# A change to a kernel

A Trainium2 kernel in raw Bass. Each change is traced through the code before it is run; then its result is given, and at the end why.

## The kernel

This version passes the check below. Parts that the changes do not touch are left out, as marked.

~~~python
import math
from contextlib import ExitStack
import concourse.bass as bass
from concourse import mybir
ALU = mybir.AluOpType
ACT = mybir.ActivationFunctionType
F32 = mybir.dt.float32
F32R = mybir.dt.float32r
BF16 = mybir.dt.bfloat16
I32 = mybir.dt.int32
X = mybir.AxisListType.X
P = 128
QMAX = 127.0
S_MIN = 1e-8
ROUND = 1.5 * 2.0**23
def split_dims(x_shape, gate_shape):
    B, H, L = x_shape
    F = gate_shape[0]
    return dict(
        B=B, H=H, L=L, F=F,
        C=L // P,
        TILES=B * H // P,
        FC=-(-F // P),
        KROW=L + P,
    )
# ... lines 26 to 35 left out
def long_filters(nc, d, log_dt, C, log_A_real, A_imag, D, lengths, k_rev, ident, ones, identb, rounder, mask):
    H, B, L, NC = d["H"], d["B"], d["L"], d["C"]
    N = log_A_real.shape[1]
    H2 = H // 2
    R = 32
    Q = L // R
    assert N == 64 and 2 * N == P and Q == R
    with ExitStack() as ctx:
        def sb(name, shape, dt=F32):
            return ctx.enter_context(nc.sbuf_tensor(name, shape, dt))
        def sem(name):
            return ctx.enter_context(nc.semaphore(name))
# ... lines 48 to 55 left out
        cols = sb("cols", [P, 4, H2])
# ... lines 57 to 74 left out
        ps_cols = ctx.enter_context(nc.psum_tensor("ps_cols", [P, 4, H2], F32))
        HB = 512 // R
        ps_k = [ctx.enter_context(nc.psum_tensor(f"ps_k{b}", [R, HB, R], F32)) for b in range(H // HB)]
# ... lines 78 to 94 left out
        def _(sp):
            sp.dma_start(logs[:, 0:P], log_A_real.rearrange("(a b) n -> a (b n)", b=2)).then_inc(loaded, 16)
            sp.dma_start(logs[:, P:P + 2], log_dt.rearrange("(a b) -> a b", b=2)).then_inc(loaded, 16)
            sp.dma_start(a_im[:], A_imag.rearrange("(a b) n -> a (b n)", b=2)).then_inc(loaded, 16)
            sp.dma_start(c_in[:], C.rearrange("(a b) n two -> a (b n) two", b=2)).then_inc(loaded, 16)
            sp.dma_start(d_row[:], D.rearrange("(a h) -> a h", a=1)).then_inc(d_loaded, 16)
            sp.dma_start(len_i[:], lengths.rearrange("(a b) -> a b", a=1).to_broadcast([P, B])).then_inc(len_loaded, 16)
            sp.wait_ge(consts_ready, 1)
            sp.dma_start(k_rev[:, L:L + P], zeros[:]).then_inc(k_stored, 16)
            sp.wait_ge(k_copied, len(ps_k))
            for hp in range(2):
                sp.dma_start(k_rev[hp:H:2, 0:L].rearrange("a (q r) -> q a r", r=R), k_sb[:, hp]).then_inc(k_stored, 16)
            sp.wait_ge(k_stored, 48)
        @block.gpsimd
        def _(pool):
            pool.memset(ident[:], 0.0).then_inc(const_step, 1)
            pool.memset(last_one[:], 0.0).then_inc(const_step, 1)
            pool.memset(d_rows[:], 0.0)
            pool.memset(zeros[:], 0.0)
            pool.memset(ones[:], 1.0)
            pool.memset(rounder[:], ROUND)
            pool.iota(power_i[:, 0, :], [[-R, R]], base=R * (Q - 1), channel_multiplier=0)
            pool.iota(power_i[:, 1, :], [[-1, R]], base=R - 1, channel_multiplier=0)
            pool.iota(place_i[:], [[P, NC]], base=P - 1, channel_multiplier=-1)
            pool.wait_ge(const_step, 2)
            pool.affine_select(out=ident[:], in_=ident[:], compare_op=ALU.not_equal, fill=1.0, base=0,
                               pattern=[[-1, P]], channel_multiplier=1).then_inc(const_step, 1)
            pool.affine_select(out=last_one[:], in_=last_one[:], compare_op=ALU.not_equal, fill=1.0,
                               base=-(R - 1), pattern=[[1, R]], channel_multiplier=0).then_inc(const_step, 1)
            pool.wait_ge(const_step, 3)
            pool.tensor_copy(identb[:], ident[:]).then_inc(consts_ready, 1)
        @block.vector
        def _(dve):
            def tick(ins):
                count[0] += 1
                ins.then_inc(dve_step, 1)
                dve.wait_ge(dve_step, count[0])
            dve.wait_ge(loaded, 64)
# ... lines 133 to 228 left out
            for b in range(len(ps_k)):
                dve.wait_ge(k_done, b + 1)
                first = b // 2 * HB
                dve.tensor_copy(k_sb[:, b % 2, first:first + HB, :], ps_k[b][:]).then_inc(k_copied, 1)
        @block.scalar
        def _(act):
            act.wait_ge(dve_step, reached["half"])
            act.activation(small[:, 10, :], small[:, 3, :], ACT.Sin).then_inc(act_small, 1)
            act.activation(small[:, 11, :], small[:, 3, :], ACT.Sin, scale=0.5).then_inc(act_small, 1)
            act.activation(small[:, 5, :], small[:, 1, :], ACT.Tanh, scale=0.5).then_inc(act_small, 1)
            flat = "p k h r -> p (k h r)"
            act.wait_ge(dve_step, reached["decay"])
            act.activation(decay[:].rearrange(flat), decay[:].rearrange(flat), ACT.Exp).then_inc(act_big, 1)
            act.wait_ge(dve_step, reached["phase"])
            act.activation(sine[:].rearrange(flat), phase[:].rearrange(flat), ACT.Sin).then_inc(act_big, 1)
            act.activation(cosine[:].rearrange(flat), phase[:].rearrange(flat), ACT.Sin, scale=0.5).then_inc(act_big, 1)
        @block.tensor
        def _(pe):
            pe.wait_ge(consts_ready, 1)
            pe.wait_ge(dve_step, reached["small"])
            for k, src in enumerate((1, 2, 14, 15)):
                last = pe.transpose(ps_cols[:, k, :], small[:, src, :], ident[0:H2, 0:H2])
            last.then_inc(cols_done, 1)
            pe.wait_ge(dve_step, reached["tables"])
            for b in range(len(ps_k)):
                hp, first = b % 2, b // 2 * HB
                rows = slice(N * hp, N * hp + N)
                pe.matmul(ps_k[b][:], last_one[:], d_rows[0:1, hp, first:first + HB, :], start=True, stop=False,
                          skip_group_check=True).then_inc(d_added, 1)
                pe.wait_ge(d_added, b + 1)
                for j in range(HB):
                    pe.matmul(ps_k[b][:, j, :], high_re[rows, first + j, :], cosine[rows, 1, first + j, :],
                              start=False, stop=False, skip_group_check=True)
                    last = pe.matmul(ps_k[b][:, j, :], high_im[rows, first + j, :], sine[rows, 1, first + j, :],
                                     start=False, stop=True, skip_group_check=True)
                last.then_inc(k_done, 1)
def convolve_and_pack(nc, d, x, w_gate, w_up, w_down, k_rev, xq_dram, s_dram, ident, ones, identb, rounder, mask,
                      wgu, wd, sx_all):
    B, H, L, F, NC, TILES, FC, KROW = (d[k] for k in ("B", "H", "L", "F", "C", "TILES", "FC", "KROW"))
    GU_ITERS = FC
    DOWN_TILES = L // P
    DOWN_FIRST = GU_ITERS
    WEIGHT_ITERS = GU_ITERS + DOWN_TILES
    GU_UNITS = 2 * GU_ITERS
    BATCHES = -(-FC // NC)
    assert WEIGHT_ITERS <= TILES and BATCHES == 3 and F % 64 == 0 and FC % 2 == 0
    with ExitStack() as ctx:
        def sb(name, shape, dt=F32):
            return ctx.enter_context(nc.sbuf_tensor(name, shape, dt))
        def psum(name, shape, dt=F32):
            return ctx.enter_context(nc.psum_tensor(name, shape, dt))
        def sem(name):
            return ctx.enter_context(nc.semaphore(name))
        w_f32 = sb("w_f32", [P, 2 * F])
        w_int = sb("w_int", [P, F], BF16)
        w_inv = sb("w_inv", [P, 2, 2])
        w_max = sb("w_max", [P, 2])
        w_s = sb("w_s", [P, 2])
        s_cols = sb("s_cols", [P, GU_UNITS + DOWN_TILES])
        s_rows = sb("s_rows", [GU_UNITS + DOWN_TILES, P])
# ... lines 289 to 303 left out
        ps_w = [psum(f"ps_w{j}", [P, NC, P], BF16) for j in range(2)]
        ps_m = psum("ps_m", [P, P])
# ... lines 306 to 308 left out
        w_loaded = [sem(f"w_loaded{j}") for j in range(4)]
        down_loaded = [sem(f"down_loaded{j}") for j in range(2)]
# ... lines 311 to 325 left out
        w_step = sem("w_step")
        w_inv_ready = sem("w_inv_ready")
        w_rounded = sem("w_rounded")
        w_int_ready = sem("w_int_ready")
        w_turned = sem("w_turned")
        w_placed = sem("w_placed")
        s_turned = sem("s_turned")
        s_copied = sem("s_copied")
        s_stored = sem("s_stored")
        def row_of(i):
            return min(P * i, F - P) if isinstance(i, int) else P * i
        stage = ["gu"]
        def gate_stage(i):
            return i < GU_ITERS if isinstance(i, int) else stage[0] == "gu"
        def has(i, end):
            return not isinstance(i, int) or i < end
        def slot(par, u):
            return slice((2 * par + u) * L, (2 * par + u + 1) * L)
        def down_cols(k):
            return slice(k * L, min(F, (k + 1) * L))
        def pieces(i, k):
            return 2 * i + k if gate_stage(i) else BATCHES * i + (GU_UNITS - BATCHES * DOWN_FIRST) + k
        def run(eng, body, between=lambda: None):
            body(0, 0)
            body(1, 1)
            stage[0] = "gu"
            with eng.Fori(2, GU_ITERS - 5, 2) as i:
                body(i, 0)
                body(i + 1, 1)
            for i in range(GU_ITERS - 4, GU_ITERS):
                body(i, i % 2)
            between()
            stage[0] = "down"
            with eng.Fori(DOWN_FIRST, WEIGHT_ITERS - 3, 2) as i:
                body(i, 0)
                body(i + 1, 1)
            for i in range(WEIGHT_ITERS - 2, TILES):
                body(i, i % 2)
        block = ctx.enter_context(nc.Block())
        @block.sync
        def _(sp):
            def load_t(i, hh):
                src = bass.AP(tensor=k_rev.tensor, offset=(2 * i + hh) * KROW, ap=[[1, P], [1, L]])
                sp.dma_start(t_raw[:, hh, :], src).then_inc(t_loaded[hh], 16)
            def load_x(i):
                for hh in range(2):
                    sp.dma_start(x_rows[hh * B:(hh + 1) * B, :],
                                 x[:, bass.ds(2 * i + hh, 1), :].squeeze(1)).then_inc(x_loaded, 16)
            def load_gu(i, par, u):
                sp.dma_start(w_f32[:, slot(par, u)], (w_gate, w_up)[u][bass.ds(row_of(i), P), :]).then_inc(
                    w_loaded[2 * par + u], 16)
            def load_down(i, par):
                sp.dma_start(w_f32[:, par * F:(par + 1) * F],
                             w_down[bass.ds((i - DOWN_FIRST) * P, P), :]).then_inc(down_loaded[par], 16)
            load_t(0, 0)
            load_x(0)
            load_t(0, 1)
            for i in range(2):
                for u in range(2):
                    load_gu(i, i, u)
# ... lines 386 to 389 left out
                load_t(1, hh)
            def body(i, par):
                if gate_stage(i):
                    if has(i, GU_ITERS - 2):
                        sp.wait_ge(w_int_ready, pieces(i, 0) + 1)
                        load_gu(i + 2, par, 0)
                elif has(i, WEIGHT_ITERS - 2):
                    sp.wait_ge(w_int_ready, pieces(i, BATCHES))
                    load_down(i + 2, par)
                if has(i, TILES - 2):
                    sp.wait_ge(x_turned, 2 * i + 4)
                    load_x(i + 2)
                    sp.wait_ge(t_lo_done, 2 * i + 3)
                    load_t(i + 2, 0)
                if gate_stage(i) and has(i, GU_ITERS - 2):
                    sp.wait_ge(w_int_ready, pieces(i, 1) + 1)
                    load_gu(i + 2, par, 1)
                if isinstance(i, int) and i == GU_ITERS - 1:
                    sp.wait_ge(w_int_ready, GU_UNITS - 1)
                    load_down(DOWN_FIRST, 0)
                    sp.wait_ge(w_int_ready, GU_UNITS)
                    load_down(DOWN_FIRST + 1, 1)
                if not isinstance(i, int) or i >= 1:
                    store_xq(i - 1)
                if has(i, TILES - 2):
                    sp.wait_ge(t_lo_done, 2 * i + 4)
                    load_t(i + 2, 1)
                if isinstance(i, int) and i == TILES - 1:
                    store_scales(1)
                    store_xq(i)
            def store_xq(i):
                sp.wait_ge(xq_ready, i + 1)
                sp.dma_start(xq_dram[bass.ds(i, 1), :, :].squeeze(0), xq[:].rearrange("p c t -> p (c t)")).then_inc(xq_stored, 16)
            def store_scales(part):
                sp.wait_ge(s_copied, part + 1)
                full = FC - 1
                if part == 0:
                    for g in range(2):
                        sp.dma_start(s_dram[g, 0:full * P].rearrange("(t p) -> t p", p=P),
                                     s_rows[g * FC:g * FC + full, :]).then_inc(s_stored, 16)
                        sp.dma_start(s_dram[g, full * P:F].rearrange("(a p) -> a p", a=1),
                                     s_rows[g * FC + full:(g + 1) * FC, P - (F - full * P):P]).then_inc(s_stored, 16)
                    sp.wait_ge(s_stored, 64)
                else:
                    sp.dma_start(s_dram[2, 0:L].rearrange("(t p) -> t p", p=P),
                                 s_rows[0:DOWN_TILES, :]).then_inc(s_stored, 16)
                    sp.wait_ge(s_stored, 80)
            run(sp, body, lambda: store_scales(0))
            sp.wait_ge(xq_stored, 16 * TILES)
        @block.gpsimd
        def _(pool):
            def split_t(i, hh):
                pool.wait_ge(t_hi_done, 2 * i + hh + 1)
                pool.tensor_tensor(t_lo[:, hh, :], t_raw[:, hh, :], t_hi[:, hh, :].bitcast(F32),
                                   ALU.subtract).then_inc(t_lo_done, 1)
            def unround(i, par, k, turned):
                if gate_stage(i):
                    pool.wait_ge(w_rounded, 2 * i + k + 1)
                    src, out = w_f32[:, slot(par, k)][:, ::-1], w_int[:, k * L:(k + 1) * L]
                else:
                    pool.wait_ge(w_rounded, i + GU_UNITS - DOWN_FIRST + 1)
                    cols = down_cols(k)
                    src, out = w_f32[:, par * F + cols.start:par * F + cols.stop], w_int[:, cols]
                if turned is not None:
                    pool.wait_ge(w_turned, turned)
                pool.tensor_tensor(out, src, rounder[:].to_broadcast([P, out.shape[1]]),
                                   ALU.subtract).then_inc(w_int_ready, 1)
            unround(0, 0, 0, None)
            split_t(0, 0)
            split_t(0, 1)
            def body(i, par):
                if has(i, TILES - 1):
                    split_t(i + 1, 0)
                if gate_stage(i):
                    unround(i, par, 1, pieces(i, 1) - 1 if not isinstance(i, int) or i >= 1 else None)
                elif has(i, WEIGHT_ITERS - 1):
                    unround(i + 1, 1 - par, 0, pieces(i, 0) + 1)
                if has(i, TILES - 1):
                    split_t(i + 1, 1)
                if gate_stage(i):
                    if has(i, GU_ITERS - 1):
                        unround(i + 1, 1 - par, 0, pieces(i, 0) + 1)
                elif has(i, WEIGHT_ITERS - 1):
                    unround(i + 1, 1 - par, 1, pieces(i, 1) + 1)
                    unround(i + 1, 1 - par, 2, pieces(i, 2) + 1)
            def first_down():
                for k in range(BATCHES):
                    unround(DOWN_FIRST, 0, k, GU_UNITS)
            run(pool, body, first_down)
        @block.scalar
        def _(act):
            def t_high(i, hh):
                act.wait_ge(t_loaded[hh], 16 * i + 16)
                if not isinstance(i, int) or i >= 1:
                    act.wait_ge(conv_done, 2 * i + hh - 1)
                act.activation(t_hi[:, hh, :], t_raw[:, hh, :], ACT.Copy).then_inc(t_hi_done, 1)
            def u_high(i, hh):
                act.wait_ge(x_turned, 2 * i + hh + 1)
                if not isinstance(i, int) or i >= 1:
                    act.wait_ge(conv_done, 2 * i + hh - 1)
                act.activation(u_hi[:, hh, :], ps_x[hh][:], ACT.Copy).then_inc(u_hi_done, 1)
            def round_gu(i, par, u):
                act.wait_ge(w_inv_ready, i + 1)
                cols = slot(par, u)
                act.activation(w_f32[:, cols], w_f32[:, cols], ACT.Copy, scale=w_inv[:, par, u:u + 1],
                               bias=ROUND).then_inc(w_rounded, 1)
            def round_down(i, par):
                act.wait_ge(w_inv_ready, i + 1)
                cols = slice(par * F, (par + 1) * F)
                act.activation(w_f32[:, cols], w_f32[:, cols], ACT.Copy, scale=w_inv[:, par, 0:1],
                               bias=ROUND).then_inc(w_rounded, 1)
            def place_w(i, par, k):
                act.wait_ge(w_turned, pieces(i, k) + 1)
                if gate_stage(i):
                    dst = wgu[:, :, bass.ds(row_of(i) + k * F, P)]
                    act.activation(dst, ps_w[k][:], ACT.Copy).then_inc(w_placed, 1)
                    return
                bank = ps_w[(BATCHES * par + k) % 2]
                cols = bass.ds((i - DOWN_FIRST) * P, P)
                whole = min(NC, F // P - NC * k)
                last = act.activation(wd[:, NC * k:NC * k + whole, cols], bank[:, 0:whole, :], ACT.Copy)
                if k == BATCHES - 1:
                    half = F % P
                    last = act.activation(wd[0:half, FC - 1, cols], bank[0:half, whole, :], ACT.Copy)
                last.then_inc(w_placed, 1)
            round_gu(0, 0, 0)
# ... lines 516 to 519 left out
            round_gu(0, 0, 1)
            def body(i, par):
                if gate_stage(i):
                    if not isinstance(i, int) or i >= 1:
                        place_w(i - 1, 1 - par, 1)
                elif has(i, WEIGHT_ITERS - 1):
                    round_down(i + 1, 1 - par)
                if has(i, TILES - 1):
                    u_high(i + 1, 0)
                    t_high(i + 1, 0)
                if gate_stage(i):
                    if has(i, GU_ITERS - 1):
                        round_gu(i + 1, 1 - par, 0)
                elif has(i, WEIGHT_ITERS):
                    place_w(i, par, 0)
                    place_w(i, par, 1)
                if gate_stage(i):
                    place_w(i, par, 0)
                if has(i, TILES - 1):
                    u_high(i + 1, 1)
                    t_high(i + 1, 1)
                if gate_stage(i):
                    if has(i, GU_ITERS - 1):
                        round_gu(i + 1, 1 - par, 1)
                elif has(i, WEIGHT_ITERS):
                    place_w(i, par, 2)
                if isinstance(i, int) and i == WEIGHT_ITERS - 1:
                    act.wait_ge(s_stored, 64)
                    act.wait_ge(s_turned, 2)
                    act.activation(s_rows[0:DOWN_TILES, :], ps_m[0:DOWN_TILES, :], ACT.Copy).then_inc(s_copied, 1)
            def first_down():
                place_w(GU_ITERS - 1, (GU_ITERS - 1) % 2, 1)
                act.wait_ge(s_turned, 1)
                act.activation(s_rows[0:GU_UNITS, :], ps_m[0:GU_UNITS, :], ACT.Copy).then_inc(s_copied, 1)
                round_down(DOWN_FIRST, 0)
            run(act, body, first_down)
        @block.vector
        def _(dve):
            def scale_w(i, par):
                n = 2 if gate_stage(i) else 1
                if gate_stage(i):
                    for u in range(2):
                        dve.wait_ge(w_loaded[2 * par + u], 8 * i - 8 * par + 16)
                        ins = dve.tensor_reduce(w_max[:, u:u + 1], w_f32[:, slot(par, u)], X, ALU.max,
                                                apply_absolute_value=True)
                else:
                    dve.wait_ge(down_loaded[par], 8 * (i - DOWN_FIRST) - 8 * par + 16)
                    ins = dve.tensor_reduce(w_max[:, 0:1], w_f32[:, par * F:(par + 1) * F], X, ALU.max,
                                            apply_absolute_value=True)
                ins.then_inc(w_step, 1)
                dve.wait_ge(w_step, 3 * i + 1)
                dve.tensor_scalar(w_s[:, 0:n], w_max[:, 0:n], 1.0 / QMAX, S_MIN, ALU.mult, ALU.max).then_inc(w_step, 1)
                dve.wait_ge(w_step, 3 * i + 2)
                if not isinstance(i, int) or i >= 2:
                    rounded = 2 * i - 2 if gate_stage(i) or (isinstance(i, int) and i < DOWN_FIRST + 2) else i + GU_UNITS - DOWN_FIRST - 1
                    if isinstance(i, int) and i >= DOWN_FIRST:
                        rounded = GU_UNITS if i < DOWN_FIRST + 2 else rounded
                    dve.wait_ge(w_rounded, rounded)
                dve.reciprocal(w_inv[:, par, 0:n], w_s[:, 0:n]).then_inc(w_inv_ready, 1)
                if gate_stage(i):
                    kept = s_cols[:, 0:GU_UNITS].rearrange("p (u t) -> p t u", u=2)[:, bass.ds(i, 1), :].squeeze(1)
                else:
                    kept = s_cols[:, bass.ds(i + GU_UNITS - DOWN_FIRST, 1)]
                dve.tensor_copy(kept, w_s[:, 0:n]).then_inc(w_step, 1)
                dve.wait_ge(w_step, 3 * i + 3)
            def u_low(i, hh):
                dve.wait_ge(u_hi_done, 2 * i + hh + 1)
                dve.tensor_tensor(u_lo[:, hh, :], ps_x[hh][:], u_hi[:, hh, :].bitcast(F32),
                                  ALU.subtract).then_inc(u_lo_done, 1)
            def mask_y(i, par, hh):
                if hh == 0 and (not isinstance(i, int) or i >= 2):
                    dve.wait_ge(xq_ready, i - 1)
                dve.wait_ge(conv_done, 2 * i + hh + 1)
                dve.tensor_tensor(y[:, par, :, hh, :], ps_y[hh][:], mask[:], ALU.mult).then_inc(y_masked, 1)
            def scale_y(i):
                dve.wait_ge(max_turned, i + 1)
                dve.tensor_reduce(t_max[:], ps_m[:], X, ALU.max).then_inc(scale_step, 1)
                dve.wait_ge(scale_step, 4 * i + 1)
                dve.tensor_scalar(t_s[:], t_max[:], 1.0 / QMAX, S_MIN, ALU.mult, ALU.max).then_inc(scale_step, 1)
                dve.wait_ge(scale_step, 4 * i + 2)
                dve.reciprocal(t_inv[:], t_s[:]).then_inc(scale_step, 1)
                dve.tensor_copy(sx_all[:, bass.ds(i, 1)], t_s[:]).then_inc(scale_step, 1)
                dve.wait_ge(scale_step, 4 * i + 4)
                dve.tensor_scalar(diag[:], ident[:], t_inv[:], None, ALU.mult).then_inc(diag_ready, 1)
            def max_y(i, par):
                dve.wait_ge(y_masked, 2 * i + 2)
                dve.tensor_reduce(y_max[:], y[:, par].rearrange("p c h b -> p (h b) c"), X, ALU.max,
                                  apply_absolute_value=True).then_inc(y_max_done, 1)
            def quantise_y(i, par):
                dve.wait_ge(inv_spread, i + 1)
                v = y[:, par].rearrange("p c h b -> p c (h b)")
                dve.tensor_tensor(v, v, ps_i[:].unsqueeze(1).to_broadcast([P, NC, P]), ALU.mult).then_inc(y_scaled, 1)
                dve.wait_ge(y_scaled, i + 1)
                if not isinstance(i, int) or i >= 1:
                    dve.wait_ge(xq_stored, 16 * i)
                dve.tensor_scalar(xq[:], v, ROUND, ROUND, ALU.add, ALU.subtract).then_inc(xq_ready, 1)
            scale_w(0, 0)
            for hh in range(2):
                u_low(0, hh)
            scale_w(1, 1)
            def body(i, par):
                mask_y(i, par, 0)
                if not isinstance(i, int) or i >= 1:
                    scale_y(i - 1)
                if has(i, TILES - 1):
                    u_low(i + 1, 0)
                if has(i, TILES) and (not isinstance(i, int) or i >= 1):
                    quantise_y(i - 1, 1 - par)
                mask_y(i, par, 1)
                max_y(i, par)
                if has(i, TILES - 1):
                    u_low(i + 1, 1)
                if has(i, WEIGHT_ITERS - 2) and not (isinstance(i, int) and GU_ITERS - 2 <= i < GU_ITERS):
                    scale_w(i + 2, par)
            def first_down():
                for i in range(DOWN_FIRST, DOWN_FIRST + 2):
                    scale_w(i, i % 2)
            run(dve, body, first_down)
            scale_y(TILES - 1)
            quantise_y(TILES - 1, (TILES - 1) % 2)
        @block.tensor
        def _(pe):
            def await_x(i, hh):
                pe.wait_ge(x_loaded, 32 * i + 32)
# ... lines 644 to 664 left out
            def turn_w(i, par, k):
                m = pieces(i, k)
                pe.wait_ge(w_int_ready, m + 1)
                if not isinstance(i, int) or m >= 2:
                    pe.wait_ge(w_placed, m - 1)
                if gate_stage(i):
                    bank, start, stop = ps_w[k], k * L, (k + 1) * L
                else:
                    cols = down_cols(k)
                    bank, start, stop = ps_w[(BATCHES * par + k) % 2], cols.start, cols.stop
                for c, f in enumerate(range(start, stop, P)):
                    width = min(P, stop - f)
                    last = pe.transpose(bank[0:width, c, :], w_int[:, f:f + width], identb[:])
                last.then_inc(w_turned, 1)
            def turn_max(i):
                pe.wait_ge(y_max_done, i + 1)
                pe.transpose(ps_m[:], y_max[:], ident[:]).then_inc(max_turned, 1)
            def spread_inv(i):
                pe.wait_ge(diag_ready, i + 1)
                pe.matmul(ps_i[:], ones[:], diag[:], start=True, stop=True).then_inc(inv_spread, 1)
            def turn_scales(first, n, at, steps):
                pe.wait_ge(diag_ready, at)
                pe.wait_ge(w_step, steps)
                pe.transpose(ps_m[0:n, :], s_cols[:, first:first + n], ident[:]).then_inc(s_turned, 1)
            pe.wait_ge(x_loaded, 32)
            for hh in range(2):
                turn_x(0, hh)
            def body(i, par):
                last_one = isinstance(i, int) and i == TILES - 1
                for hh in range(2):
                    convolve(i, hh)
                    if not last_one:
                        await_x(i + 1, hh)
                    if not isinstance(i, int) or i >= 1:
                        if hh == 0:
                            turn_max(i - 1)
                        else:
                            spread_inv(i - 1)
                    if not last_one:
                        turn_x(i + 1, hh)
                    if has(i, WEIGHT_ITERS):
                        turn_w(i, par, hh if gate_stage(i) else 2 * hh)
                        if hh == 0 and not gate_stage(i):
                            turn_w(i, par, 1)
                if isinstance(i, int) and i == GU_ITERS - 1:
                    turn_scales(0, GU_UNITS, i, 3 * GU_ITERS)
                if isinstance(i, int) and i == WEIGHT_ITERS - 1:
                    turn_scales(GU_UNITS, DOWN_TILES, i, 3 * WEIGHT_ITERS)
                    pe.wait_ge(s_copied, 2)
            run(pe, body, lambda: pe.wait_ge(s_copied, 1))
            turn_max(TILES - 1)
            spread_inv(TILES - 1)
def feed_forward(nc, d, x, out, xq_dram, s_dram, identb, rounder, wgu, wd, sx_all):
    B, H, L, F, NC, TILES, FC = (d[k] for k in ("B", "H", "L", "F", "C", "TILES", "FC"))
    W = 512
    PAIRS = -(-F // W)
    HALVES = L // W
    assert PAIRS == 6 and HALVES == 2 and TILES % 2 == 0
    def piece(j):
        return slice(j * W, min(F, (j + 1) * W))
# ... lines 725 to 727 left out
    with ExitStack() as ctx:
        def sb(name, shape, dt=F32):
            return ctx.enter_context(nc.sbuf_tensor(name, shape, dt))
        def psum(name, shape, dt=F32):
            return ctx.enter_context(nc.psum_tensor(name, shape, dt))
        def sem(name):
            return ctx.enter_context(nc.semaphore(name))
# ... lines 735 to 769 left out
        out_ready = sem("out_ready")
        def run(eng, body):
            body(0, 0)
            body(1, 1)
            with eng.Fori(2, TILES - 3, 2) as t:
                body(t, 0)
                body(t + 1, 1)
            for t in range(TILES - 2, TILES):
                body(t, t % 2)
# ... lines 779 to 782 left out
        def _(sp):
            def load_xq(t, par):
                sp.dma_start(xq[:, par].rearrange("p c t -> p (c t)"), xq_dram[bass.ds(t, 1), :, :].squeeze(0)).then_inc(xq_loaded[par], 16)
            def load_res(t):
                for hh in range(2):
                    sp.dma_start(res[hh * B:(hh + 1) * B, :], x[:, bass.ds(2 * t + hh, 1), :].squeeze(1)).then_inc(res_loaded, 16)
            def store(t):
                sp.wait_ge(out_ready, HALVES * t + HALVES)
                for hh in range(2):
                    sp.dma_start(out[:, bass.ds(2 * t + hh, 1), :].squeeze(1), res[hh * B:(hh + 1) * B, :]).then_inc(out_stored, 16)
            load_xq(0, 0)
            for k, dst in enumerate((s_gate, s_up)):
                sp.dma_start(dst[:], s_dram[k:k + 1, 0:F].to_broadcast([P, F])).then_inc(scales_loaded, 16)
            load_xq(1, 1)
            sp.dma_start(s_down[:], s_dram[2:3, 0:L].to_broadcast([P, L])).then_inc(scales_loaded, 16)
            load_res(0)
            def body(t, par):
                if later(t, 2):
                    store(t - 2)
                    sp.wait_ge(out_stored, 32 * t - 32)
                    load_res(t - 1)
                if not isinstance(t, int) or t + 2 < TILES:
                    sp.wait_ge(gu_done, 2 * PAIRS * t + 2 * PAIRS)
                    load_xq(t + 2, par)
            run(sp, body)
            for t in (TILES - 2, TILES - 1):
                store(t)
                sp.wait_ge(out_stored, 32 * t + 32)
                if t + 1 < TILES:
                    load_res(t + 1)
        @block.tensor
        def _(pe):
            def gate_up(t, par, j):
                cols = piece(j)
                n = cols.stop - cols.start
                for k, (bank, first) in enumerate(((ps_g[j % 2], 0), (ps_u[j % 2], F))):
                    if later(t, 1) or j >= 2:
                        pe.wait_ge(gu_scaled, 2 * PAIRS * t + 2 * j + k - 3)
                    for c in range(NC):
                        last = pe.matmul(bank[:, 0:n], xq[:, par, c, :],
                                         wgu[:, NC - 1 - c, first + cols.start:first + cols.stop],
                                         start=(c == 0), stop=(c == NC - 1))
                    last.then_inc(gu_done, 1)
            def turn_h(t, j):
                m = PAIRS * t + j
                pe.wait_ge(h_int_ready, m + 1)
                if later(t, 1) or j >= 2:
                    pe.wait_ge(h_placed, m - 1)
                for k, (c, f, width) in enumerate(chunks(j)):
                    last = pe.transpose(ps_t[j % 2][0:width, k, :], h_int[:, f:f + width], identb[:])
                last.then_inc(h_turned, 1)
            def down(t):
                pe.wait_ge(h_placed, PAIRS * t + PAIRS)
                for o in range(HALVES):
                    if later(t, 1):
                        pe.wait_ge(out_ready, HALVES * t - HALVES + o + 1)
                    for c in range(FC):
                        width = min(P, F - c * P)
                        last = pe.matmul(ps_o[o][:], h_t[0:width, c, :], wd[0:width, c, o * W:(o + 1) * W],
                                         start=(c == 0), stop=(c == FC - 1))
                    last.then_inc(down_done, 1)
            def body(t, par):
                pe.wait_ge(xq_loaded[par], (8 * t + 16) if par == 0 else (8 * t + 8))
                for j in range(PAIRS):
                    gate_up(t, par, j)
                    if later(t, 1) and 2 <= j < 5:
                        turn_h(t - 1, 2 * j - 4)
                        turn_h(t - 1, 2 * j - 3)
                if later(t, 1):
                    down(t - 1)
            run(pe, body)
            for j in range(PAIRS):
                turn_h(TILES - 1, j)
            down(TILES - 1)
        @block.vector
        def _(dve):
# ... lines 859 to 867 left out
            def product(t, par, j):
# ... lines 869 to 872 left out
                dve.wait_ge(gu_scaled, 2 * m + 2)
                dve.tensor_tensor(h[:, par, cols], g_buf[:, j % 2, 0:n], u_buf[:, j % 2, 0:n], ALU.mult).then_inc(h_ready, 1)
                dve.wait_ge(h_ready, m + 1)
                dve.tensor_reduce(h_max[:, par, j:j + 1], h[:, par, cols], X, ALU.max,
                                  apply_absolute_value=True).then_inc(h_maxed, 1)
            def scale_h(t, par):
                dve.wait_ge(h_maxed, PAIRS * t + PAIRS)
                dve.tensor_reduce(h_top[:], h_max[:, par, :], X, ALU.max).then_inc(h_scale, 1)
                dve.wait_ge(h_scale, 2 * t + 1)
                dve.tensor_scalar(h_s[:, par:par + 1], h_top[:], 1.0 / QMAX, S_MIN, ALU.mult, ALU.max).then_inc(h_scale, 1)
                dve.wait_ge(h_scale, 2 * t + 2)
                dve.reciprocal(h_inv[:, par:par + 1], h_s[:, par:par + 1]).then_inc(h_inv_ready, 1)
            def finish(t, par):
                dve.wait_ge(res_loaded, 32 * t + 32)
                for o in range(HALVES):
# ... lines 888 to 891 left out
                    dve.wait_ge(down_scaled, HALVES * t + o + 1)
                    dve.tensor_tensor(res[:, cols], ps_o[o][:], res[:, cols], ALU.add).then_inc(out_ready, 1)
            def body(t, par):
                for j in range(PAIRS):
                    scale(t, j)
                    if j >= 1:
                        product(t, par, j - 1)
                    if j == 1 and later(t, 2):
                        finish(t - 2, par)
                product(t, par, PAIRS - 1)
                scale_h(t, par)
# ... lines 903 to 906 left out
        def _(act):
            def silu(t, j):
                n = piece(j).stop - piece(j).start
                act.wait_ge(gu_scaled, 2 * PAIRS * t + 2 * j + 1)
                act.activation(g_buf[:, j % 2, 0:n], g_buf[:, j % 2, 0:n], ACT.Silu).then_inc(silu_done, 1)
            def round_h(t, par, j):
                cols = piece(j)
                if j == 0:
                    act.wait_ge(h_inv_ready, t + 1)
                act.activation(h[:, par, cols], h[:, par, cols], ACT.Copy, scale=h_inv[:, par:par + 1],
                               bias=ROUND).then_inc(h_rounded, 1)
            def place_h(t, j):
                act.wait_ge(h_turned, PAIRS * t + j + 1)
                if j == 0 and later(t, 1):
                    act.wait_ge(down_done, HALVES * t)
                whole = [c for c in chunks(j) if c[2] == P]
                c0 = whole[0][0]
                last = act.activation(h_t[:, c0:c0 + len(whole), :], ps_t[j % 2][:, 0:len(whole), :], ACT.Copy)
                for c, _, width in chunks(j)[len(whole):]:
                    last = act.activation(h_t[0:width, c, :], ps_t[j % 2][0:width, len(whole), :], ACT.Copy)
                last.then_inc(h_placed, 1)
            def body(t, par):
                for j in range(PAIRS):
                    if later(t, 1) and j < 3:
                        round_h(t - 1, 1 - par, 2 * j)
                        round_h(t - 1, 1 - par, 2 * j + 1)
                    silu(t, j)
                    if later(t, 1) and 2 <= j < 5:
                        place_h(t - 1, 2 * j - 4)
                        place_h(t - 1, 2 * j - 3)
            run(act, body)
            for j in range(PAIRS):
                round_h(TILES - 1, 1, j)
            for j in range(PAIRS):
                place_h(TILES - 1, j)
        @block.gpsimd
        def _(pool):
            def unround(t, par, j):
                m = PAIRS * t + j
                pool.wait_ge(h_rounded, m + 1)
                if later(t, 1):
                    pool.wait_ge(h_turned, m - PAIRS + 1)
                n = piece(j).stop - piece(j).start
                pool.tensor_tensor(h_int[:, piece(j)], h[:, par, piece(j)], rounder[:].to_broadcast([P, n]),
                                   ALU.subtract).then_inc(h_int_ready, 1)
            def body(t, par):
                for j in range(PAIRS):
                    unround(t, par, j)
            run(pool, body)
def build(nc, x, lengths, log_dt, C, log_A_real, A_imag, D, w_gate, w_up, w_down, out):
    d = split_dims(x.shape, w_gate.shape)
    k_rev = nc.dram_tensor("k_rev", [d["H"], d["KROW"]], F32).ap()
    xq_dram = nc.dram_tensor("xq_dram", [d["TILES"], P, d["L"]], BF16).ap()
    s_dram = nc.dram_tensor("s_dram", [3, d["F"]], F32).ap()
    with ExitStack() as ctx:
        def sb(name, shape, dt=F32):
            return ctx.enter_context(nc.sbuf_tensor(name, shape, dt))
# ... lines 964 to 968 left out
        with ExitStack() as early:
            ident = early.enter_context(nc.sbuf_tensor("ident", [P, P], F32))
            ones = early.enter_context(nc.sbuf_tensor("ones", [P, P], F32))
            mask = early.enter_context(nc.sbuf_tensor("mask", [P, d["C"], d["B"]], BF16))
# ... lines 973 to 976 left out
_INS = ["x", "itok_B_78_3631", "L0_cond_log_dt", "L0_cond_C", "L0_cond_log_A_real", "L0_cond_A_imag", "L0_cond_D",
        "L0_ffn_w_gate", "L0_ffn_w_up", "L0_ffn_w_down"]
def kernel(**inputs):
# ... lines 980 to 985 left out
    for name in _INS:
        a = _np.ascontiguousarray(inputs[name])
        arrays[f"in_{name}"] = a
        args.append(nc.dram_tensor(f"in_{name}", a.shape, _mybir.dt.from_np(a.dtype), kind="ExternalInput").ap())
    out = nc.dram_tensor("out_x", arrays["in_x"].shape, _mybir.dt.float32, kind="ExternalOutput").ap()
# ... lines 991 to 994 left out
~~~

## The check

Each version is built for the chip and then run in the instruction-level simulator with its race detector on. The run must end, and the outputs must be finite and agree with the reference within bounds. A version can fail by a data race, a semaphore race, a deadlock, NaN or inf, wrong values, a read of memory that it has not written, or a refusal by the build. The simulator fills memory that was never written with NaN and refuses most reads of bytes that still belong to an earlier tile.

## Change 1, to the kernel above

~~~diff
--- before.py
+++ after.py
@@ -267,8 +267,8 @@
     B, H, L, F, NC, TILES, FC, KROW = (d[k] for k in ("B", "H", "L", "F", "C", "TILES", "FC", "KROW"))
     GU_ITERS = FC
     DOWN_TILES = L // P
-    DOWN_FIRST = GU_ITERS
-    WEIGHT_ITERS = GU_ITERS + DOWN_TILES
+    DOWN_FIRST = GU_ITERS + 1
+    WEIGHT_ITERS = DOWN_FIRST + DOWN_TILES
     GU_UNITS = 2 * GU_ITERS
     BATCHES = -(-FC // NC)
     assert WEIGHT_ITERS <= TILES and BATCHES == 3 and F % 64 == 0 and FC % 2 == 0
@@ -340,7 +340,16 @@
         def has(i, end):
             return not isinstance(i, int) or i < end
         def slot(par, u):
-            return slice((2 * par + u) * L, (2 * par + u + 1) * L)
+            start = par * (2 * F - 2 * L) + u * L
+            return slice(start, start + L)
+        def down_slot(par):
+            return (par + DOWN_FIRST) % 2
+        def down_half(par):
+            return slice(down_slot(par) * F, (down_slot(par) + 1) * F)
+        def down_stage(i):
+            return DOWN_FIRST <= i < WEIGHT_ITERS if isinstance(i, int) else stage[0] == "down"
+        def weight_turn(i):
+            return i if gate_stage(i) else i - (DOWN_FIRST - GU_ITERS)
         def down_cols(k):
             return slice(k * L, min(F, (k + 1) * L))
         def pieces(i, k):
@@ -352,13 +361,13 @@
             with eng.Fori(2, GU_ITERS - 5, 2) as i:
                 body(i, 0)
                 body(i + 1, 1)
-            for i in range(GU_ITERS - 4, GU_ITERS):
+            for i in range(GU_ITERS - 4, DOWN_FIRST):
                 body(i, i % 2)
             between()
             stage[0] = "down"
             with eng.Fori(DOWN_FIRST, WEIGHT_ITERS - 3, 2) as i:
-                body(i, 0)
-                body(i + 1, 1)
+                body(i, DOWN_FIRST % 2)
+                body(i + 1, 1 - DOWN_FIRST % 2)
             for i in range(WEIGHT_ITERS - 2, TILES):
                 body(i, i % 2)
         block = ctx.enter_context(nc.Block())
@@ -375,8 +384,8 @@
                 sp.dma_start(w_f32[:, slot(par, u)], (w_gate, w_up)[u][bass.ds(row_of(i), P), :]).then_inc(
                     w_loaded[2 * par + u], 16)
             def load_down(i, par):
-                sp.dma_start(w_f32[:, par * F:(par + 1) * F],
-                             w_down[bass.ds((i - DOWN_FIRST) * P, P), :]).then_inc(down_loaded[par], 16)
+                sp.dma_start(w_f32[:, down_half(par)],
+                             w_down[bass.ds((i - DOWN_FIRST) * P, P), :]).then_inc(down_loaded[down_slot(par)], 16)
             load_t(0, 0)
             load_x(0)
             load_t(0, 1)
@@ -393,7 +402,7 @@
                     if has(i, GU_ITERS - 2):
                         sp.wait_ge(w_int_ready, pieces(i, 0) + 1)
                         load_gu(i + 2, par, 0)
-                elif has(i, WEIGHT_ITERS - 2):
+                elif down_stage(i) and has(i, WEIGHT_ITERS - 2):
                     sp.wait_ge(w_int_ready, pieces(i, BATCHES))
                     load_down(i + 2, par)
                 if has(i, TILES - 2):
@@ -404,11 +413,10 @@
                 if gate_stage(i) and has(i, GU_ITERS - 2):
                     sp.wait_ge(w_int_ready, pieces(i, 1) + 1)
                     load_gu(i + 2, par, 1)
-                if isinstance(i, int) and i == GU_ITERS - 1:
-                    sp.wait_ge(w_int_ready, GU_UNITS - 1)
-                    load_down(DOWN_FIRST, 0)
-                    sp.wait_ge(w_int_ready, GU_UNITS)
-                    load_down(DOWN_FIRST + 1, 1)
+                if isinstance(i, int) and GU_ITERS - 2 <= i < GU_ITERS:
+                    first = DOWN_FIRST + i - (GU_ITERS - 2)
+                    sp.wait_ge(w_int_ready, pieces(i, 1) + 1)
+                    load_down(first, first % 2)
                 if not isinstance(i, int) or i >= 1:
                     store_xq(i - 1)
                 if has(i, TILES - 2):
@@ -449,7 +457,7 @@
                 else:
                     pool.wait_ge(w_rounded, i + GU_UNITS - DOWN_FIRST + 1)
                     cols = down_cols(k)
-                    src, out = w_f32[:, par * F + cols.start:par * F + cols.stop], w_int[:, cols]
+                    src, out = w_f32[:, down_half(par)][:, cols], w_int[:, cols]
                 if turned is not None:
                     pool.wait_ge(w_turned, turned)
                 pool.tensor_tensor(out, src, rounder[:].to_broadcast([P, out.shape[1]]),
@@ -463,19 +471,16 @@
                 if gate_stage(i):
                     unround(i, par, 1, pieces(i, 1) - 1 if not isinstance(i, int) or i >= 1 else None)
                 elif has(i, WEIGHT_ITERS - 1):
-                    unround(i + 1, 1 - par, 0, pieces(i, 0) + 1)
+                    unround(i + 1, 1 - par, 0, pieces(i, 0) + 1 if down_stage(i) else GU_UNITS)
                 if has(i, TILES - 1):
                     split_t(i + 1, 1)
                 if gate_stage(i):
                     if has(i, GU_ITERS - 1):
                         unround(i + 1, 1 - par, 0, pieces(i, 0) + 1)
                 elif has(i, WEIGHT_ITERS - 1):
-                    unround(i + 1, 1 - par, 1, pieces(i, 1) + 1)
-                    unround(i + 1, 1 - par, 2, pieces(i, 2) + 1)
-            def first_down():
-                for k in range(BATCHES):
-                    unround(DOWN_FIRST, 0, k, GU_UNITS)
-            run(pool, body, first_down)
+                    unround(i + 1, 1 - par, 1, pieces(i, 1) + 1 if down_stage(i) else GU_UNITS)
+                    unround(i + 1, 1 - par, 2, pieces(i, 2) + 1 if down_stage(i) else GU_UNITS)
+            run(pool, body)
         @block.scalar
         def _(act):
             def t_high(i, hh):
@@ -494,8 +499,8 @@
                 act.activation(w_f32[:, cols], w_f32[:, cols], ACT.Copy, scale=w_inv[:, par, u:u + 1],
                                bias=ROUND).then_inc(w_rounded, 1)
             def round_down(i, par):
-                act.wait_ge(w_inv_ready, i + 1)
-                cols = slice(par * F, (par + 1) * F)
+                act.wait_ge(w_inv_ready, weight_turn(i) + 1)
+                cols = down_half(par)
                 act.activation(w_f32[:, cols], w_f32[:, cols], ACT.Copy, scale=w_inv[:, par, 0:1],
                                bias=ROUND).then_inc(w_rounded, 1)
             def place_w(i, par, k):
@@ -504,7 +509,7 @@
                     dst = wgu[:, :, bass.ds(row_of(i) + k * F, P)]
                     act.activation(dst, ps_w[k][:], ACT.Copy).then_inc(w_placed, 1)
                     return
-                bank = ps_w[(BATCHES * par + k) % 2]
+                bank = ps_w[(BATCHES * down_slot(par) + k) % 2]
                 cols = bass.ds((i - DOWN_FIRST) * P, P)
                 whole = min(NC, F // P - NC * k)
                 last = act.activation(wd[:, NC * k:NC * k + whole, cols], bank[:, 0:whole, :], ACT.Copy)
@@ -523,6 +528,8 @@
                     if not isinstance(i, int) or i >= 1:
                         place_w(i - 1, 1 - par, 1)
                 elif has(i, WEIGHT_ITERS - 1):
+                    if isinstance(i, int) and i == GU_ITERS:
+                        place_w(i - 1, 1 - par, 1)
                     round_down(i + 1, 1 - par)
                 if has(i, TILES - 1):
                     u_high(i + 1, 0)
@@ -530,7 +537,7 @@
                 if gate_stage(i):
                     if has(i, GU_ITERS - 1):
                         round_gu(i + 1, 1 - par, 0)
-                elif has(i, WEIGHT_ITERS):
+                elif down_stage(i):
                     place_w(i, par, 0)
                     place_w(i, par, 1)
                 if gate_stage(i):
@@ -541,39 +548,42 @@
                 if gate_stage(i):
                     if has(i, GU_ITERS - 1):
                         round_gu(i + 1, 1 - par, 1)
-                elif has(i, WEIGHT_ITERS):
+                elif down_stage(i):
                     place_w(i, par, 2)
+                if isinstance(i, int) and i == GU_ITERS:
+                    act.wait_ge(s_turned, 1)
+                    act.activation(s_rows[0:GU_UNITS, :], ps_m[0:GU_UNITS, :], ACT.Copy).then_inc(s_copied, 1)
                 if isinstance(i, int) and i == WEIGHT_ITERS - 1:
                     act.wait_ge(s_stored, 64)
                     act.wait_ge(s_turned, 2)
                     act.activation(s_rows[0:DOWN_TILES, :], ps_m[0:DOWN_TILES, :], ACT.Copy).then_inc(s_copied, 1)
-            def first_down():
-                place_w(GU_ITERS - 1, (GU_ITERS - 1) % 2, 1)
-                act.wait_ge(s_turned, 1)
-                act.activation(s_rows[0:GU_UNITS, :], ps_m[0:GU_UNITS, :], ACT.Copy).then_inc(s_copied, 1)
-                round_down(DOWN_FIRST, 0)
-            run(act, body, first_down)
+            run(act, body)
         @block.vector
         def _(dve):
+            def first_max(i, par):
+                dve.wait_ge(w_loaded[2 * par], 8 * i - 8 * par + 16)
+                dve.tensor_reduce(w_max[:, 0:1], w_f32[:, slot(par, 0)], X, ALU.max, apply_absolute_value=True)
             def scale_w(i, par):
                 n = 2 if gate_stage(i) else 1
                 if gate_stage(i):
-                    for u in range(2):
-                        dve.wait_ge(w_loaded[2 * par + u], 8 * i - 8 * par + 16)
-                        ins = dve.tensor_reduce(w_max[:, u:u + 1], w_f32[:, slot(par, u)], X, ALU.max,
-                                                apply_absolute_value=True)
+                    dve.wait_ge(w_loaded[2 * par + 1], 8 * i - 8 * par + 16)
+                    ins = dve.tensor_reduce(w_max[:, 1:2], w_f32[:, slot(par, 1)], X, ALU.max,
+                                            apply_absolute_value=True)
                 else:
-                    dve.wait_ge(down_loaded[par], 8 * (i - DOWN_FIRST) - 8 * par + 16)
-                    ins = dve.tensor_reduce(w_max[:, 0:1], w_f32[:, par * F:(par + 1) * F], X, ALU.max,
+                    q = down_slot(par)
+                    dve.wait_ge(down_loaded[q], 8 * (i - DOWN_FIRST) - 8 * q + 16)
+                    ins = dve.tensor_reduce(w_max[:, 0:1], w_f32[:, down_half(par)], X, ALU.max,
                                             apply_absolute_value=True)
                 ins.then_inc(w_step, 1)
-                dve.wait_ge(w_step, 3 * i + 1)
+                turn = weight_turn(i)
+                dve.wait_ge(w_step, 3 * turn + 1)
                 dve.tensor_scalar(w_s[:, 0:n], w_max[:, 0:n], 1.0 / QMAX, S_MIN, ALU.mult, ALU.max).then_inc(w_step, 1)
-                dve.wait_ge(w_step, 3 * i + 2)
+                dve.wait_ge(w_step, 3 * turn + 2)
                 if not isinstance(i, int) or i >= 2:
-                    rounded = 2 * i - 2 if gate_stage(i) or (isinstance(i, int) and i < DOWN_FIRST + 2) else i + GU_UNITS - DOWN_FIRST - 1
-                    if isinstance(i, int) and i >= DOWN_FIRST:
-                        rounded = GU_UNITS if i < DOWN_FIRST + 2 else rounded
+                    if gate_stage(i):
+                        rounded = 2 * i - 2
+                    else:
+                        rounded = GU_UNITS if isinstance(i, int) and i < DOWN_FIRST + 2 else i + GU_UNITS - DOWN_FIRST - 1
                     dve.wait_ge(w_rounded, rounded)
                 dve.reciprocal(w_inv[:, par, 0:n], w_s[:, 0:n]).then_inc(w_inv_ready, 1)
                 if gate_stage(i):
@@ -581,7 +591,7 @@
                 else:
                     kept = s_cols[:, bass.ds(i + GU_UNITS - DOWN_FIRST, 1)]
                 dve.tensor_copy(kept, w_s[:, 0:n]).then_inc(w_step, 1)
-                dve.wait_ge(w_step, 3 * i + 3)
+                dve.wait_ge(w_step, 3 * turn + 3)
             def u_low(i, hh):
                 dve.wait_ge(u_hi_done, 2 * i + hh + 1)
                 dve.tensor_tensor(u_lo[:, hh, :], ps_x[hh][:], u_hi[:, hh, :].bitcast(F32),
@@ -613,28 +623,30 @@
                 if not isinstance(i, int) or i >= 1:
                     dve.wait_ge(xq_stored, 16 * i)
                 dve.tensor_scalar(xq[:], v, ROUND, ROUND, ALU.add, ALU.subtract).then_inc(xq_ready, 1)
+            first_max(0, 0)
             scale_w(0, 0)
             for hh in range(2):
                 u_low(0, hh)
-            scale_w(1, 1)
+            first_max(1, 1)
             def body(i, par):
                 mask_y(i, par, 0)
                 if not isinstance(i, int) or i >= 1:
                     scale_y(i - 1)
                 if has(i, TILES - 1):
                     u_low(i + 1, 0)
-                if has(i, TILES) and (not isinstance(i, int) or i >= 1):
+                if gate_stage(i) and has(i, GU_ITERS - 1):
+                    scale_w(i + 1, 1 - par)
+                if not isinstance(i, int) or i >= 1:
                     quantise_y(i - 1, 1 - par)
                 mask_y(i, par, 1)
                 max_y(i, par)
                 if has(i, TILES - 1):
                     u_low(i + 1, 1)
-                if has(i, WEIGHT_ITERS - 2) and not (isinstance(i, int) and GU_ITERS - 2 <= i < GU_ITERS):
+                if gate_stage(i) and has(i, GU_ITERS - 2):
+                    first_max(i + 2, par)
+                elif not isinstance(i, int) or DOWN_FIRST - 2 <= i < WEIGHT_ITERS - 2:
                     scale_w(i + 2, par)
-            def first_down():
-                for i in range(DOWN_FIRST, DOWN_FIRST + 2):
-                    scale_w(i, i % 2)
-            run(dve, body, first_down)
+            run(dve, body)
             scale_y(TILES - 1)
             quantise_y(TILES - 1, (TILES - 1) % 2)
         @block.tensor
@@ -671,7 +683,7 @@
                     bank, start, stop = ps_w[k], k * L, (k + 1) * L
                 else:
                     cols = down_cols(k)
-                    bank, start, stop = ps_w[(BATCHES * par + k) % 2], cols.start, cols.stop
+                    bank, start, stop = ps_w[(BATCHES * down_slot(par) + k) % 2], cols.start, cols.stop
                 for c, f in enumerate(range(start, stop, P)):
                     width = min(P, stop - f)
                     last = pe.transpose(bank[0:width, c, :], w_int[:, f:f + width], identb[:])
@@ -702,14 +714,14 @@
                             spread_inv(i - 1)
                     if not last_one:
                         turn_x(i + 1, hh)
-                    if has(i, WEIGHT_ITERS):
+                    if gate_stage(i) or down_stage(i):
                         turn_w(i, par, hh if gate_stage(i) else 2 * hh)
                         if hh == 0 and not gate_stage(i):
                             turn_w(i, par, 1)
-                if isinstance(i, int) and i == GU_ITERS - 1:
+                if isinstance(i, int) and i == GU_ITERS:
                     turn_scales(0, GU_UNITS, i, 3 * GU_ITERS)
                 if isinstance(i, int) and i == WEIGHT_ITERS - 1:
-                    turn_scales(GU_UNITS, DOWN_TILES, i, 3 * WEIGHT_ITERS)
+                    turn_scales(GU_UNITS, DOWN_TILES, i, 3 * (GU_ITERS + DOWN_TILES))
                     pe.wait_ge(s_copied, 2)
             run(pe, body, lambda: pe.wait_ge(s_copied, 1))
             turn_max(TILES - 1)
~~~

### Trace

1. The hunks in order.
- Constants: `DOWN_FIRST = GU_ITERS + 1`, `WEIGHT_ITERS` one larger.
- Helpers: `slot` moved; `down_slot`, `down_half`, `down_stage`, `weight_turn` added.
- `run`: the unrolled part reaches `DOWN_FIRST`; the down loop takes parity `DOWN_FIRST % 2`.
- sync: `load_down` target and semaphore index; first two down loads moved.
- gpsimd: down source columns; `first_down` gone, its work put in body `GU_ITERS`.
- scalar: `round_down`, `place_w` bank, last gate placement, scale copy moved.
- vector: `first_max` split from `scale_w`, whose position changes; counts use `weight_turn`.
- tensor: `turn_w` bank and guard; `turn_scales` one body later.

2. Sizes. `HALVES == 2` with `W = 512` gives L=1024, NC=8. `PAIRS == 6`, F%64==0, even FC and the `F % P` half fit F=2752, FC=22 (FC=24 is also possible). The two-half tile gives B=64, TILES=H/2. H=64 is a plausible size, giving TILES=32. Then GU_ITERS=22, DOWN_FIRST=23, WEIGHT_ITERS=31 and the assertion `WEIGHT_ITERS <= TILES` holds. With FC=24 and TILES=32 it would fail; the shapes are not printed, so this stays a small residual.

3. Loop cover. `Fori(2, 17, 2)` runs 2..17, then 18..22 unrolled, then `Fori(23, 28, 2)` runs 23..28, then 29..31. Every tile runs once. The down loop passes 1 for odd 23 and 0 for 24, equal to `i % 2`.

4. Does the new `w_f32` geometry overlap? `slot(0,·)` is 0..2048 and `slot(1,·)` is 3456..5504. `down_half` is 0..2752 for odd tiles (`down_slot(1)` = 0) and 2752..5504 for even ones. Tile 23 is loaded in body 20 after `w_int_ready` >= `pieces(20,1)+1` = 42, so both units of tile 20 have been read by gpsimd. Tile 21 lives at 3456 and above, clear of 0..2752. Tile 24 is loaded in body 21 after 44, when tile 21 is done too. Maximum and rounding precede unrounding by `w_inv_ready` and `w_rounded`, so their reads are ordered as well.

5. Down load counts. `down_loaded[q]` waits are 16 for tile 23 (q=0), 8-8+16 = 16 for 24 (q=1), 32 for 25. Reload in body 23 waits `pieces(23,3)` = 69-25+3 = 47, which is units 44..46 of tile 23 done. Bodies 23..28 load 25..30; body 22 loads nothing because `down_stage(22)` is false; 29 is stopped by `has`.

6. gpsimd. Body 22 does `unround(23, 1, k, GU_UNITS)` for k=0,1,2. The wait on `w_rounded` is 23+44-23+1 = 45, met by `round_down(23)`. `w_turned` >= 44 covers all gate reads of `w_int`. Body 23 waits 45 for piece 0 of tile 24 (`pieces(23,0)+1`), then 46 and 47, matching the reads of each column range. Body 29 is the last, making tile 30.

7. Vector, who writes `w_max[:,0:1]` before each `scale_w`? Prologue: `first_max(0)`, `scale_w(0)`, `first_max(1)`. Body 0: `scale_w(1)`, `first_max(2)`. Body 19 does `first_max(21)`, body 20 `scale_w(21)`, and body 20 makes no further maximum. Body 21 makes `scale_w(23)`, body 22 `scale_w(24)`, bodies 23..28 make 25..30. None is missed or repeated.
The write in `first_max` has no increment. The later reduce carries `w_step`, and `tensor_scalar` waits for it; the Trainium skill (VectorE: DVE Perf Modes) says an intervening DVE op or a semaphore removes the stale read, and both stand here. The reverse hazard, `first_max(i+2)` over the read of `w_max`, is closed by the preceding `wait_ge(w_step, 3 * turn + 3)`.

8. `w_step` and `w_inv_ready`. Tiles 0..21 leave 66 and 22. Tile 23 has `weight_turn` 22, so waits are 67, 68, 69 and `round_down(23)` waits 23. Tile 30 ends at 90 = `3 * (GU_ITERS + DOWN_TILES)`. Kept columns run 44..51, inside `s_cols` of 52.

9. `w_inv` reuse. Gate tile i waits `w_rounded` 2i-2, all of tile i-2. Tiles 23 and 24 wait 44; tile 21 was the last odd user, 20 the last even. Tile 25 waits 25+44-23-1 = 45, tile 23 rounded. No early overwrite.

10. Does the new place of `scale_w(i+1)`, behind `u_low(i+1,0)` and still ahead of `quantise_y(i-1)`, form a cycle? Take i=10. `scale_w(11)` needs `w_loaded[3]`, from sync body 9, issued after `w_int_ready` 20 (gpsimd body 9, fed by `round_gu(9,·,1)` in scalar body 8), and needs `w_rounded` 20, also scalar body 8. Nothing there needs `quantise_y(9)`. Scalar body 10 waits `w_inv_ready` 12 after `u_high(11,0)` and `t_high(11,0)`; vector's earlier `u_low(11,0)` needs only that `u_high`. `first_max(12)` at body end needs the load at the head of sync body 10, after `w_int_ready` 21, made in gpsimd body 9; sync's intervening `store_xq(8)` needs `quantise_y(8)` of vector body 9. No back edge appears.
At the start, scalar body 0 waits `w_inv_ready` 2, made in vector body 0 after `u_low(1,0)`, whose `u_high(1,0)` comes first on scalar.

11. Bridge body 22 on scalar. `place_w(21, 1, 1)` waits `w_turned` 44, then `round_down(23)` waits 23, produced at the end of vector body 21. No down placement runs. `u_high(23,1)` needs `conv_done` 46, from tile 22. Then `wait_ge(s_turned, 1)`; the transpose sits at the end of tensor body 22, which needs `diag_ready` 22 from early vector body 22 and `w_step` 66. `sync`'s `store_scales(0)` follows `s_copied`. No cycle found.

12. `ps_m` ownership. `diag_ready` >= 22 follows vector's read for tile 21; the scale transpose writes; scalar reads; tensor waits `s_copied` 1 before `turn_max(22)`. At body 30 the same with `diag_ready` 30, `w_step` 90 and `s_copied` 2. `s_rows` is rewritten only after `s_stored` 64. Columns 0..43 being transposed differ from 44, 45 that vector may be writing.

13. `ps_w` banks. Unit 43 is bank 1; tile 23 (`down_slot` 0) uses 0,1,0, tile 24 uses 1,0,1, so bank = m % 2. `wait_ge(w_placed, m - 1)` covers unit m-2 of the same bank, and scalar places 42, 43, 44 in unit order. Body 31 has no turn, since `down_stage(31)` is false.

14. `convolve`, `turn_x` and a few scalar prologue lines are left out; the diff does not touch them. The new operands are column slices of existing tensors, engines unchanged; no space grows.

15. No fault was found. The riskiest access is the early load of tile 23 over columns 0..2752 while tile 21 is live; `start = par * (2 * F - 2 * L) + u * L` and the wait at `pieces(i, 1) + 1` close it. The remaining risk is a missed cycle through `convolve` or tighter shapes than inferred. The forecast is that the version passes.

Verdict before the run: it passes the check (chance of passing: 88 in 100).

### Result

The version passed the check.

## Why change 1 passed

A near version deadlocked:

~~~text
DeadlockException: Deadlock detected!
simulate(): machine quiescent with 7 timeline(s) still parked — deadlock:
  Core 0: DVE waits for an instruction of its own.
  The program has branches, so an instruction said to be still to come may never run.
  Core 0: DVE is stuck at I-2076 (EventSemaphore, just before kernel.py:603): xq_ready (Sem135) is 26 and must be >= 27. DVE I-2093 (TensorScalarPtr, kernel.py:625) would add 1, but comes 10 instructions after this wait, on the same engine; 4 more instructions would add to it.
[cut]
~~~

From that version to this one:

~~~diff
--- before.py
+++ after.py
@@ -269,5 +269,5 @@
     DOWN_TILES = L // P
     DOWN_FIRST = GU_ITERS + 1
-    WEIGHT_ITERS = GU_ITERS + DOWN_TILES
+    WEIGHT_ITERS = DOWN_FIRST + DOWN_TILES
     GU_UNITS = 2 * GU_ITERS
     BATCHES = -(-FC // NC)
~~~

`run` covers the down tiles in two parts: `eng.Fori(DOWN_FIRST, WEIGHT_ITERS - 3, 2)` takes two tiles a trip, then `range(WEIGHT_ITERS - 2, TILES)` takes the rest. They meet only if `WEIGHT_ITERS - DOWN_FIRST` is even. With `WEIGHT_ITERS = DOWN_FIRST + DOWN_TILES`, it is 8. For 22 gate tiles the loop covers 23..28 and the tail starts at 29.

The near version kept `WEIGHT_ITERS = GU_ITERS + DOWN_TILES`, 30, with `DOWN_FIRST` at 23. The distance is 7: `Fori(23, 27, 2)` covers 23..26, and `range(28, TILES)` starts at 28. Body 27 runs on no engine.

Body 26 runs `quantise_y(25)`, so `xq_ready` reaches 26. Body 28 begins with `mask_y(28, 0, 0)`, whose `dve.wait_ge(xq_ready, i - 1)` asks for 27. `quantise_y(26)` belonged to body 27. The next increment on the vector queue, `quantise_y(27)`, stands behind the wait in body 28. This matches the message: 26, must be >= 27, increment later on the same engine. The numbers also fix `GU_ITERS + DOWN_TILES` at 30.

The rule comes from the code and the message: an in-order queue cannot pass a wait whose missing increment is skipped or comes later.

On a chip. No chip run of this version is shown, and a pass in the simulator leaves that open.

The trace in hindsight. The forecast was right. Step 3 decided it: it ran both loops by hand and found each tile once, 23..28 and then 29..31, which is exactly what the near version breaks. Steps 8, 12 and 13 recount correctly at the bridge: `w_step` 66 then 67 to 90, `diag_ready` 22 and 30, bank equal to m % 2. Step 2 took the gate tile count and TILES partly by guess; the near version's 26 and 27 confirm 22 gate tiles, while TILES itself is not printed. Steps 10 and 11 looked for cycles although `convolve` is left out, and the pass settles that doubt for the simulator. Step 15 called the early load the riskiest access; the nearer danger was the loop cover that step 3 had closed.

To carry over. When a stage boundary of a loop unrolled by two moves by one, recompute every bound derived from it and list the tiles covered by loop and tail, since an odd distance drops a whole body and its semaphore increments.
